# A change to a kernel

A Trainium2 kernel in raw Bass. Each change is traced through the code before it is run; then its result is given, and at the end why.

## The inputs

The reference program's inputs, by name, type and shape:

~~~text
x: float32 [6250, 256]
src: int32 [200000]
dst: int32 [200000]
L0_gnn_W: float32 [256, 256]
L0_gnn_att_src: float32 [4, 64]
L0_gnn_att_dst: float32 [4, 64]
L0_mix_W_qkv: float32 [256, 768]
L0_mix_b_qkv: float32 [768]
L0_mix_W_out: float32 [256, 256]
L0_mix_b_out: float32 [256]
L0_ffn_Wr: float32 [256, 8]
L0_ffn_br: float32 [8]
L0_ffn_W1: float32 [8, 256, 256]
L0_ffn_b1: float32 [8, 256]
L0_ffn_g1: float32 [8, 256]
L0_ffn_be1: float32 [8, 256]
L0_ffn_m1: float32 [8, 256]
L0_ffn_v1: float32 [8, 256]
L0_ffn_W2: float32 [8, 256, 256]
L0_ffn_b2: float32 [8, 256]
L0_ffn_g2: float32 [8, 256]
L0_ffn_be2: float32 [8, 256]
L0_ffn_m2: float32 [8, 256]
L0_ffn_v2: float32 [8, 256]
L0_ffn_Wo: float32 [8, 256, 256]
L0_ffn_bo: float32 [8, 256]
~~~

## The kernel

This version passes the check below. Parts that the changes do not touch are left out, as marked.

~~~python
from contextlib import ExitStack
import numpy as np
import concourse.bass as bass
from concourse import mybir
ALU = mybir.AluOpType
ACT = mybir.ActivationFunctionType
AX = mybir.AxisListType.X
F32 = mybir.dt.float32
BF16 = mybir.dt.bfloat16
I32 = mybir.dt.int32
I16 = mybir.dt.int16
P = 128
N, D = 6250, 256
HEADS, HD = 4, 64
NB = -(-N // P)
NPAD = NB * P
EDGES = 200000
CH = 4
GE = CH * P
NG = -(-EDGES // GE)
NX = NB - 1
SV = 8
NS = -(-(NG + NX) // SV)
NVT = 448
VT = NVT // P + 1
NGP = NG + 1
IT = -(-NGP * CH // P)
LROWS = NVT
ROWS = max(NGP, IT * P * P // GE)
RING, PACE = 16, 2
IDX = 9
XB, PB = 3, 4
NODST = 7000
BIG = 1.0e34
HC = HD + 1
RW = HEADS * HC
TW = RW + HEADS
AW = RW + 2 * HEADS
MW = 2 * D + 2
E, LN_EPS, BN_EPS, DIV_EPS, NORM_EPS = 8, 1e-5, 1e-3, 1e-7, 1e-12
IB = 7
NI = NB // IB
IN_ = IB * P
HN = IN_ // 2
SLOPE = 0.2
ONE = 1
KP = -(-NB // 2)
PRE = 4
FIN = KP - PRE
C_ID, C_IOTA, C_VALID, C_BOUND, C_THR, C_W = 0, P, 2 * P, 2 * P + NB, 2 * P + NB + 1, 2 * P + NB + 2
def bc(ap, axis, n):
    a = ap.unsqueeze(axis)
    shape = list(a.shape)
    shape[axis] = n
    return a.to_broadcast(shape)
def settle(eng, sem):
    eng.sem_inc(sem, 1)
class Mem:
    sems = []
    def __init__(self, nc, ctx):
        self.nc, self.ctx, self.counts = nc, ctx, []
    def sb(self, name, shape, dt=F32):
        return self.ctx.enter_context(self.nc.sbuf_tensor(name, shape, dt))
    def ps(self, name, shape, dt=F32):
        return self.ctx.enter_context(self.nc.psum_tensor(name, shape, dt))
    def sem(self, name):
        Mem.sems.append(self.nc.alloc_semaphore(name=name))
        return Mem.sems[-1]
    def count(self, name):
        self.counts.append(self.sem(name))
        return self.counts[-1]
    @staticmethod
    def clear(nc):
        nc.clear_and_free_semaphores(Mem.sems)
        nc.all_engine_barrier()
        Mem.sems = []
# ... lines 77 to 95 left out
def prepare(nc, io, dr, K):
    with ExitStack() as ctx:
        m = Mem(nc, ctx)
        W = Given(m, io, K)
# ... lines 100 to 151 left out
        def whole(c):
            return slice(c * IB, (c + 1) * IB)
        def nodes(ap, b, n):
            return ap[b * P:(b + n) * P, :].rearrange("(j p) c -> p j c", p=P)
# ... lines 156 to 158 left out
                def turned(c):
                    sp.dma_start(xt7[c % XB][:].rearrange("p j k n -> p j (k n)"),
                                 io["xt"][whole(c)].rearrange("j p c -> p j c")).then_inc(xt_in[c % XB], 16)
                def plain(c):
                    sp.dma_start(x7[c % XB][:], nodes(io["x"], c * IB, IB)).then_inc(x_in[c % XB], 16)
# ... lines 164 to 212 left out
                def count_blocks():
                    pe.wait_ge(ones_set, 1)
                    pe.wait_ge(reached_d, 1)
                    pe.matmul(ps_g[:, 0:NVT], ones[:], reached[:], start=True, stop=True).then_inc(summed, 1)
                def sum_columns():
                    pe.wait_ge(wraw_d, 1)
                    for kh in range(2):
                        mm = pe.matmul(ps_s[:, 0:AW], ones[:], wcat[:, kh, :], start=(kh == 0), stop=(kh == 1))
                    mm.then_inc(wsum_d, 1)
                def turn_groups():
                    pe.wait_ge(groups_d, 1)
                    for t in range(VT):
                        pe.transpose(ps_g[0:rows[t], t * P:(t + 1) * P], grp[:, t * P:t * P + rows[t]], ident).then_inc(gt_d, 1)
# ... lines 226 to 247 left out
                def sum_keys_queries():
                    pe.wait_ge(qk_ready, 1)
                    pe.wait_ge(wvt_ready, 1)
                    for i, w in enumerate((K.wq, K.wk)):
                        for kh in range(2):
                            mm = pe.matmul(ps_g[:, i * D:(i + 1) * D], ones[:], w[:, kh, :], start=(kh == 0), stop=(kh == 1))
                    mm.then_inc(qk_summed, 1)
# ... lines 255 to 266 left out
                def sum_values():
                    pe.wait_ge(wvo_out, 1)
                    for kh in range(2):
                        mm = pe.matmul(ps_s[:, 0:D], ones[:], K.wvo[:, kh, :], start=(kh == 0), stop=(kh == 1))
                    mm.then_inc(wvo_summed, 1)
# ... lines 272 to 293 left out
                def root(c):
                    act.wait_ge(var_d, c + 1)
                    act.activation(K.rs[:, 0, whole(c)], var[:, whole(c)], ACT.Sqrt).then_inc(std_d, 1)
                def row(c, j):
                    b = c * IB + j
                    if j == 0:
                        act.wait_ge(rstd_d, c + 1)
                    act.wait_ge(proj_d, b + 1)
                    act.activation(K.acc[:, b, :], ps_p[b % PB][:, 0:AW], ACT.Copy, scale=K.rs[:, 1, b:b + 1]).then_inc(rows_d, 1)
                def store(k):
                    lo, hi = parts[k]
                    act.wait_ge(acc_ones, k + 1)
                    act.dma_start(nodes(dr["table"], lo, hi - lo), K.acc[:, lo:hi, 0:TW]).then_inc(table_stored, 16)
                def lists_out(t):
                    r = rows[t]
                    act.wait_ge(last_t, t + 1)
                    act.copy(K.last[:, t * GE:t * GE + r * CH].rearrange("p (v j) -> p j v", j=CH),
                             ps_l[:, 0:GE].rearrange("p (j v) -> p j v", j=CH)[:, :, 0:r]).then_inc(lastc_d, 1)
# ... lines 312 to 329 left out
                def link(ins):
                    steps[0] += 1
                    ins.then_inc(dch, 1)
                    dve.wait_ge(dch, steps[0])
# ... lines 334 to 344 left out
                def rstd(c):
                    dve.wait_ge(std_d, c + 1)
                    dve.reciprocal(K.rs[:, 1, whole(c)], K.rs[:, 0, whole(c)]).then_inc(rstd_d, 1)
# ... lines 348 to 366 left out
                def less_mean(w, sums, done):
                    dve.scalar_tensor_tensor(w, bc(sums, 1, 2), -1.0 / D, w, ALU.mult, ALU.add).then_inc(done, 1)
# ... lines 369 to 384 left out
                def indices():
                    dve.wait_ge(gt_d, VT)
                    for t in range(VT):
                        link(dve.tensor_copy(gidx[0:rows[t], t:t + 1], ps_g[0:rows[t], t * P:t * P + 1]))
                    dve.engine_nop().then_inc(gidx_d, 1)
                def breaks():
                    link(dve.memset(same[:, 0:1], 0.0))
                    link(dve.tensor_tensor(same[:, 1:NVT], blkf[:, 1:NVT], blkf[:, 0:NVT - 1], ALU.is_equal))
                    link(dve.memset(same[:, 0:NVT:SV], 0.0))
                    link(dve.tensor_scalar(same[:], same[:], -1.0, BIG, ALU.add, ALU.mult))
                    link(dve.tensor_copy(K.brk[:], bc(same[:].rearrange("p (s v) -> p s v", v=SV), 2, HEADS)))
# ... lines 396 to 433 left out
                def centred():
                    dve.engine_nop().then_inc(qk_ready, 1)
                    dve.engine_nop().then_inc(bq_ready, 1)
                    dve.tensor_copy(bvr[:], bc(bvc[:], 2, P)).then_inc(bvr_ready, 1)
# ... lines 438 to 440 left out
                        dve.engine_nop().then_inc(var_ready, 1)
                        return
                    dve.wait_ge(std_ready, 1)
                    link(dve.reciprocal(std[:], std[:]))
                    link(dve.tensor_tensor(K.bns[:], bnp[:, 2:4, :], std[:], ALU.mult))
                    link(dve.tensor_tensor(bnp[:, 0:2, :], bnp[:, 0:2, :], bnp[:, 6:8, :], ALU.subtract))
                    link(dve.tensor_tensor(bnp[:, 0:2, :], bnp[:, 0:2, :], K.bns[:], ALU.mult))
                    link(dve.tensor_tensor(K.bnb[:], bnp[:, 0:2, :], bnp[:, 4:6, :], ALU.add))
                def value_weights():
                    dve.wait_ge(wv_turned, 1)
                    dve.tensor_copy(wvt[:].rearrange("p c a b -> p (c a b)"), ps_g[:]).then_inc(wvt_ready, 1)
                def keys_queries():
                    dve.wait_ge(qk_summed, 1)
                    for i, w in enumerate((K.wq, K.wk)):
                        less_mean(w[:], ps_g[:, i * D:(i + 1) * D], dch)
                        steps[0] += 1
                    dve.wait_ge(dch, steps[0])
                def folded():
                    dve.wait_ge(wvo, 1)
                    dve.tensor_copy(K.wvo[:], ps_s[:].rearrange("p (a b) -> p a b", b=D)).then_inc(wvo_out, 1)
                    dve.wait_ge(bvw, 1)
                    link(dve.tensor_copy(K.bvw[:], ps_r[:, 0:D]))
                    link(dve.tensor_tensor(K.cb[:], K.bvw[:], bout[:], ALU.add))
                    dve.wait_ge(wvo_summed, 1)
                    dve.wait_ge(wvo_out, 1)
                    less_mean(K.wvo[:], ps_s[:, 0:D], wvo_out)
                    dve.wait_ge(wvo_out, 2)
                link(dve.memset(wcat[:, :, HD:RW:HC], 0.0))
                dve.memset(ones[:], 1.0).then_inc(ones_set, 1)
                dve.memset(xrows[:, :, GE:GE + 1], 0).then_inc(rows_set, 1)
                dve.memset(lastf[:, GE - 1:GE], 1.0).then_inc(last_d, 1)
                reach()
                gat_columns()
                stat(0)
                dve.wait_ge(wsum_d, 1)
                less_mean(wcat[:], ps_s[:, 0:AW], wcat_d)
                rstd(0)
                groups()
                stat(1)
                indices()
                freed()
                rstd(1)
                stat(2)
                centre(0)
                rstd(2)
                casts(0)
                breaks()
                stat(3)
                centre(1)
                rstd(3)
                centred()
                spreads(0)
                casts(1)
                value_weights()
                batch_norms(0)
                stat(4)
                rstd(4)
                spreads(1)
                casts(2)
                stat(5)
                rstd(5)
                spreads(2)
                casts(3)
                stat(6)
                words()
                rstd(6)
                spreads(3)
                keys_queries()
                folded()
                batch_norms(1)
ATTEND_COUNTS = """
    hot_built dst_scaled segments_done asrc_turned fmax_done fmax_turned tails_done max_summed state_loaded gone_done sv_done max_with_state
    running_max state_saved old_shifted old_done fold_z fold_leaky fold_arg fold_done hot_turned hot_t_done looked_up score_z score_leaky score_less
    score_capped weights_done values_copied q_turned q_squared q_fourth mix_products mix_copied hot_widened max_joined tail_first tail_second
    tail_third pair_parts max_shifted max_leaky y_done y_summed acc_scaled acc_done asrc_packed iota_set weights_spread fold_spread groups_landed
    k_products k_biased k_squared k_less k_scales k_normed k_sums_done k_sums_added k_columns_added one_set k_rooted kv_products kv_done root_bounded
    root_turned kv_shifted first_small1 first_small2 first_root first_small3 first_base diagonals""".split()
def attend(nc, io, dr, K):
    with ExitStack() as ctx:
        m = Mem(nc, ctx)
        xg = K.xg
        OCT = 8
        idx = [m.sb(f"idx{k}", [P, OCT * CH], I32) for k in range(IDX)]
        idx_in = [m.sem(f"idx_in{k}") for k in range(IDX)]
        hot = [m.sb(f"hot{q}", [P, SV, CH, P], BF16) for q in range(2)]
        hotw = [m.sb(f"hotw{q}", [P, CH, P]) for q in range(2)]
        hot_t = m.sb("hot_t", [P, SV, CH * P], BF16)
        y = [m.sb(f"y{q}", [P, CH, RW]) for q in range(2)]
        dlist = m.sb("dlist", [HEADS * SV, GE], I32)
        dbig = m.sb("dbig", [HEADS * SV, GE])
        step_ = m.sb("seg_step", [HEADS * SV, GE])
        asrc = m.sb("asrc", [P, CH, HEADS, SV])
        fmax = m.sb("fmax", [HEADS * SV, GE])
        tails = m.sb("tails", [P, 2, SV, CH, HEADS])
        tail = m.sb("tail", [P, SV, CH, 3 * HEADS + 1], BF16)
        pair_rest = m.sb("pair_rest", [P, 2, HEADS * SV])
        pair = m.sb("pair", [P, 3, 2 * HEADS, SV], BF16)
        st = m.sb("st", [P, 4 + 3 * HEADS * SV])
        sv_ = m.sb("sv", [P, HEADS * SV])
        gone = m.sb("gone", [P, SV])
        zz = m.sb("zz", [P, 4, HEADS * SV])
        fo = m.sb("fo", [P, HEADS * SV])
        sc = m.sb("sc", [P, SV * CH * HEADS])
        w = m.sb("w", [P, SV * CH, HEADS])
        ps_t, ps_fml, ps_q, ps_v = (m.ps(n, [P, 512]) for n in ("ps_at", "ps_fml", "ps_q", "ps_v"))
        NM = 3 * HEADS + 1
        FF, FM = CH * HEADS * SV, CH * HEADS * SV + SV * NM
        ps_f, ps_m, ps_l = ps_fml[:, 0:FF], ps_fml[:, FF:FM], ps_fml[:, FM:FM + SV * CH * 2 * HEADS]
        iota = ps_v[:, 0:P]
        w_v = ps_v[:, P:P + SV * CH * HEADS].rearrange("p (c h) -> p c h", h=HEADS)
        fo_v = ps_v[:, P + SV * CH * HEADS:P + SV * CH * HEADS + HEADS * SV]
        xb = m.sb("xb", [P, 2, D])
        kn, kk = m.sb("kn", [P, 2, D]), m.sb("kk", [P, MW])
        xnk = m.sb("xnk", [P, 2, D])
        ats = m.sb("k_xn_sums", [P, 2, D])
        diag = [ats[:, 0, q * P:(q + 1) * P] for q in range(2)]
        std, rstd = K.rs[:, 0, :], K.rs[:, 1, :]
        ks, col, root = m.sb("ks", [P, 4, 2]), m.sb("k_sums", [P, 4]), m.sb("k_root", [P, 4])
        one = m.sb("one", [P, 1])
        small = m.sb("small_a", [P, 6, IB])
        first_in = m.sem("first_nodes_in")
        q2t, q4t, mixed = kn[:, 0, :].rearrange("p (k n) -> p k n", n=P), kn[:, 1, :].rearrange("p (k n) -> p k n", n=P), kk
        xb_in, mix_out, xk_in, xn_in, xr_in = m.sem("xb_in"), K.mix_out, m.sem("xk_in"), m.sem("xn_in"), m.sem("x_rows_in")
        bq_in = m.sem("bq_in")
        ps_o = [m.ps(f"ps_o{i}", [P, 2 * CH * P], BF16) for i in range(2)]
        ps_y = [m.ps(f"ps_y{i}", [P, 512]) for i in range(2)]
        got = [m.sem(f"gathered{q}") for q in range(2)]
        settled, settled_act = K.att["settled_a"], K.att["settled_act"]
        dl_in = m.sem("dlist_in")
        (hot_d, dbig_d, step_d, at_d, fmax_d, ft_d, tail_d, sm_d, loaded, gone_d, sv_d, mx_d, run_d,
         saved, old1, old_d, z_d, lk_d, fa_d, fo_d, ho_d, ht_d, look_d, s1_d, s2_d, s3_d, s4_d, w_d,
         vo_d, qt_d, q2_d, q4_d, mix_d, mixc_d, hotw_d, msum_d, tp1_d, tp2_d, tp3_d, pp_d, z1_d, lk1_d,
         y_d, py_d, sc_d, acc_d, as_d, iota_d, wv_d, fov_d, landed,
         k_d, kb_d, k2_d, kr1_d, kr_d, kn_d, ka_d, kas_d, col_d, one_d, root_d, kv_d, kvs_d, lim_d, rec_d, kv1_d,
         fq1_d, fq2_d, froot_d, fq3_d, base_d, dg_d) = (K.att[n] for n in ATTEND_COUNTS)
        SN, S0, S1, S2 = 1, 1, 1 + HEADS * SV, 1 + 2 * HEADS * SV
        def hv(t, at):
            return t[:, at:at + HEADS * SV].rearrange("p (h v) -> p h v", v=SV)
        def following(q, i, n):
            return 1 - q, i + q, lambda k: n(k) + k
        def steps(body):
            for s in range(NS):
                body(s % 2, s // 2, lambda k, s=s: s * k)
        def pair_at(s):
            return PRE + s if s < FIN else None
        def mixes(s):
            n, double = s - FIN - 1, NB - (NS - FIN - 1)
            if n < 0:
                return ()
            return (2 * n, 2 * n + 1) if n < double else (n + double,)
        def visits_in(s):
            return min(SV, NG + NX - s * SV)
        def seen(s):
            return s * SV
        def first_bank(p):
            return (ps_y[1], ps_t)[p % 2]
        assert sum(map(visits_in, range(NS))) == NG + NX
        def width(p):
            return min(2, NB - 2 * p)
        assert sum(len(mixes(s)) for s in range(NS)) == NB and mixes(NS - 1)[-1] == NB - 1
        FREE = (NS - 1)
        assert FREE * SV - NX >= NG + 1 - RING // 2
        with nc.Block() as block:
            @block.gpsimd
            def _(pool):
                def octet(q, o, first):
                    pool.wait_ge(idx_in[o % IDX], 16 * (o // IDX) + 16)
                    settle(pool, settled)
                    for u in range(min(OCT, NG - o * OCT)):
                        if u % PACE == 0:
                            free = pool.value_load(K.freed[0:1, bass.ds(o * (OCT // PACE) + u // PACE, 1)],
                                                   min_val=ONE, max_val=ONE + NG + NX)
                            pool.wait_ge(y_d, free)
                            settle(pool, settled)
                        for j in range(CH):
                            if j == CH - 1 and not (first and u == 0):
                                pool.wait_ge(got[(u - 1) % 2], o * (16 * CH * OCT // 2) + 16 * CH * ((u - 1) // 2 + 1))
                                pool.sem_inc(landed, 1)
                            c = u * CH + j
                            pool.indirect_dma_start(
                                xg[:, q * OCT + u, j, :], None, dr["table"],
                                bass.IndirectOffsetOnAxis(ap=idx[o % IDX][:, c:c + 1], axis=0)).then_inc(got[u % 2], 16)
                for o in range(NGP // OCT):
                    octet(o % 2, o, o == 0)
                pool.wait_ge(got[(NG - 1) % 2], 16 * CH * ((NG + 1) // 2))
                pool.sem_inc(landed, 1)
                for c in K.exp.values():
                    pool.sem_inc(c, ONE)
                pool.sem_inc(K.exp["hidden_done"], 4)
            @block.sync
            def _(sp):
                def rows_in(q, i, n):
                    sp.wait_ge(dbig_d, ONE + n(1) + 1)
                    for h in range(HEADS):
                        sp.dma_start(dlist[h * SV:(h + 1) * SV, :],
                                     dr["dst"][bass.ds(n(SV), SV), :]).then_inc(dl_in, 16)
                def turned_in(p):
                    sp.wait_ge(k_d, ONE + p)
                    sp.dma_start(xb[:, 0:width(p), :], io["xt"][2 * p:2 * p + width(p)].rearrange("j p c -> p j c")).then_inc(xk_in, 16)
                def plain_in(p):
                    sp.wait_ge(ka_d, ONE + p)
                    sp.dma_start(xnk[:, 0:width(p), :], io["x"][2 * p * P:(2 * p + width(p)) * P, :]
                                 .rearrange("(j p) c -> p j c", p=P)).then_inc(xn_in, 16)
                def block_in(b):
                    sp.wait_ge(k_d, ONE + KP)
                    sp.wait_ge(ka_d, ONE + KP)
                    sp.wait_ge(qt_d, ONE + b)
                    sp.dma_start(xnk[:, b % 2, :], io["x"][b * P:(b + 1) * P, :]).then_inc(xr_in, 16)
                    sp.dma_start(xb[:, 0, :], io["xt"][b]).then_inc(xb_in, 16)
                def mixed_out(b):
                    sp.wait_ge(mixc_d, ONE + b + 1)
                    sp.dma_start(dr["mix"][b * P:(b + 1) * P, :], mixed[:]).then_inc(mix_out, 16)
                def sources_in(o):
                    if o >= IDX:
                        sp.wait_ge(landed, ONE + (o - IDX + 1) * OCT)
                    sp.dma_start(idx[o % IDX][:], io["src"][o]).then_inc(idx_in[o % IDX], 16)
                def body(q, i, n):
# ... lines 658 to 669 left out
                    if n(1) == FREE:
                        sp.wait_ge(mix_out, 16 + 16 * IB)
                        sp.wait_ge(y_d, ONE + FREE * SV)
                        sp.dma_start(K.t7, dr["mix"][0:IN_, :].rearrange("(j p) c -> p j c", p=P)).then_inc(first_in, 16)
                    for b in mixes(n(1)):
# ... lines 675 to 677 left out
                for o in range(IDX):
                    sources_in(o)
                turned_in(0)
                plain_in(0)
                sp.wait_ge(dbig_d, ONE + 1)
                for h in range(HEADS):
                    sp.dma_start(dlist[h * SV:(h + 1) * SV, :], dr["dst"][0:SV, :]).then_inc(dl_in, 16)
                for p in range(PRE):
                    turned_in(p + 1)
                    plain_in(p + 1)
                steps(body)
                sp.wait_ge(mix_out, 16 + 16 * NB)
                sp.wait_ge(first_in, 16)
            @block.scalar
            def _(act):
                def scaled(q, i, n):
                    act.wait_ge(dl_in, n(16 * HEADS) + 16 * HEADS)
                    act.wait_ge(step_d, ONE + n(2))
                    act.mul(dbig[:], dlist[:], BIG).then_inc(dbig_d, 1)
                def visits(n):
                    words = []
                    for k in range(2):
                        words.append(nc.values_load(K.slot[0:1, bass.ds(n(2) + k, 1)], engines=[act.engine], min_val=0, max_val=(1 << 16) - 1,
                                                    skip_runtime_bounds_check_because="four slots of four bits"))
                        yield
                    need = []
                    for v in (visits_in(n(1)) - 2, visits_in(n(1)) - 1):
                        need.append(act.value_load(K.need[0:1, bass.ds(n(SV) + v, 1)], min_val=ONE + 1, max_val=ONE + NGP))
                        yield
                    slot = [nc.s_assert_within(act.snap((words[v // 4] >> (4 * (v % 4))) & (RING - 1)), 0, RING - 1,
                                               skip_runtime_bounds_check_because="four bits") for v in range(SV)]
                    for v in range(SV):
                        act.to_reg(slot[v])
                        if v % 4 == 3:
                            ahead["step"] = slot, need
                            yield
                def turned(p, n):
                    act.wait_ge(ho_d, ONE + n(SV // 2) + (p + 1))
                    act.copy(hot_t[:, 2 * p:2 * p + 2, :].rearrange("p v n -> p (v n)"), ps_o[p % 2][:]).then_inc(ht_d, 1)
                def body(q, i, n):
                    slot, need = ahead["step"]
                    act.wait_ge(at_d, ONE + n(CH))
                    act.wait_ge(s1_d, ONE + n(1))
                    for v in range(SV):
                        if v in (0, visits_in(n(1)) - 1):
                            act.wait_ge(landed, need[v > 0])
                            settle(act, settled_act)
                        pick = act.copy(asrc[:, :, :, v], xg[:, bass.ds(slot[v], 1), :, RW:TW].rearrange("p o j h -> p (o j) h"))
                    pick.then_inc(as_d, 1)
                    act.wait_ge(look_d, ONE + n(1))
                    for p in range(2):
                        turned(p, n)
                    keyed, blocks = pair_at(n(1)), mixes(n(1))
                    if keyed is not None:
                        square(keyed)
                    if n(1) == FIN:
                        act.wait_ge(col_d, ONE + KP)
                        act.activation(root[:, 0:2], col[:, 2:4], ACT.Sqrt).then_inc(root_d, 1)
                    if blocks:
                        fourth(blocks[0])
                    if len(blocks) == 2:
                        diagonal(blocks[1])
                    if FIN <= n(1) < NS - 1:
                        diagonal(mixes(n(1) + 1)[0])
                    for p in range(2, SV // 2):
                        turned(p, n)
                    if keyed is not None:
                        normed(keyed)
                    for v in range(2):
                        widen(v, q, n)
                    if blocks:
                        mix_copy(blocks[0])
                    act.wait_ge(fa_d, ONE + n(1) + 1)
                    act.wait_ge(acc_d, ONE + seen(n(1)))
                    act.activation(fo[:], zz[:, 3, :], ACT.Exp).then_inc(fo_d, 1)
                    if n(1) < NS - 1:
                        scaled(*following(q, i, n))
                    act.wait_ge(s4_d, ONE + n(1) + 1)
                    act.activation(w[:], sc[:].rearrange("p (c h) -> p c h", h=HEADS), ACT.Exp).then_inc(w_d, 1)
                    for v in range(visits_in(n(1))):
                        if v >= 2:
                            widen(v, q, n)
                        if 1 <= v <= 6 and n(1) < NS - 1:
                            if v == 1:
                                after = visits(following(q, i, n)[2])
                            next(after)
                        if v == visits_in(n(1)) - 1 < 6 and n(1) < NS - 1:
                            for _ in after:
                                pass
                        if len(blocks) == 2 and v == 0:
                            fourth(blocks[1])
                        if v == 0 and n(1) == NS - 1:
                            act.wait_ge(first_in, 16)
                            act.activation(small[:, 2, :].unsqueeze(2), K.t7[:, :, D + 1:D + 2], ACT.Sqrt).then_inc(froot_d, 1)
                        if len(blocks) == 2 and v == 3:
                            mix_copy(blocks[1])
                def square(p):
                    bank = first_bank(p) if p < PRE else ps_q
                    act.wait_ge(kb_d, ONE + p + 1)
                    for k in range(width(p)):
                        at = bank[:, k * D:(k + 1) * D]
                        sq = act.activation(at, at, ACT.Square, accum_out=ks[:, 0, k:k + 1])
                    sq.then_inc(k2_d, 1)
                def normed(p):
                    bank = first_bank(p) if p < PRE else ps_q
                    act.wait_ge(kr_d, ONE + p + 1)
                    act.wait_ge(ka_d, ONE + p)
                    for k in range(width(p)):
                        at = bank[:, k * D:(k + 1) * D]
                        act.activation(kn[:, k, :], at, ACT.Copy, scale=ks[:, 3, k:k + 1])
                        sq = act.activation(kk[:, k * D:(k + 1) * D], at, ACT.Square, scale=ks[:, 2, k:k + 1])
                    sq.then_inc(kn_d, 1)
                def fourth(b):
                    act.wait_ge(qt_d, ONE + b + 1)
                    act.wait_ge(mix_d, ONE + b)
                    act.wait_ge(mix_out, b * 16 + 16)
                    act.activation(q2t[:].rearrange("p k n -> p (k n)"), ps_q[:, 0:D], ACT.Square).then_inc(q2_d, 1)
                    act.wait_ge(q2_d, ONE + b + 1)
                    act.activation(q4t[:], q2t[:], ACT.Square).then_inc(q4_d, 1)
                    act.activation(mixed[:, D + 2:MW], ps_q[:, D:2 * D], ACT.Copy, scale=rstd[:, b:b + 1]).then_inc(vo_d, 1)
                def diagonal(b):
                    act.wait_ge(kv_d, ONE + 1)
                    if b > 1:
                        act.wait_ge(qt_d, ONE + b - 1)
                    act.activation(diag[b % 2], K.cst[:, C_ID:C_ID + P], ACT.Copy, scale=std[:, b:b + 1]).then_inc(dg_d, 1)
                def mix_copy(b):
                    act.wait_ge(mix_d, ONE + b + 1)
                    act.copy(mixed[:, 0:D + 2], ps_q[:, 0:D + 2]).then_inc(mixc_d, 1)
                def widen(v, q, n):
                    act.wait_ge(hot_d, ONE + n(4) + 4)
                    act.wait_ge(py_d, ONE + seen(n(1)) + max(v - 1, 0))
                    act.copy(hotw[v % 2][:], hot[q][:, v, :, :]).then_inc(hotw_d, 1)
                ahead = {}
                for _ in visits(lambda k: 0):
                    pass
                scaled(0, 0, lambda k: 0)
                square(0)
                for p in range(PRE):
                    normed(p)
                    if p + 1 < PRE:
                        square(p + 1)
                steps(body)
            @block.tensor
            def _(pe):
                ident = K.cst[:, C_ID:C_ID + P]
                def turn(p, q, n):
                    pe.wait_ge(hot_d, ONE + n(4) + 4)
                    pe.wait_ge(ht_d, ONE + n(SV // 2) + max(p - 1, 0))
                    for v in (2 * p, 2 * p + 1):
                        for j in range(CH):
                            at = (v % 2 * CH + j) * P
                            mm = pe.transpose(ps_o[p % 2][:, at:at + P], hot[q][:, v, j, :], K.cstb[:, 0:P])
                    mm.then_inc(ho_d, 1)
                def body(q, i, n):
                    pe.wait_ge(fmax_d, ONE + n(1))
                    pe.wait_ge(as_d, ONE + n(1) + 1)
                    for j in range(CH):
                        pe.transpose(ps_t[0:HEADS * SV, j * P:(j + 1) * P],
# ... lines 836 to 872 left out
                    if keyed is not None:
                        pe.wait_ge(acc_d, ONE + seen(n(1)))
                        gram(keyed)
                    if len(blocks) == 2:
                        queries(blocks[1])
                    for v in range(visits_in(n(1))):
                        pe.wait_ge(hotw_d, ONE + seen(n(1)) + (v + 1))
                        pe.wait_ge(y_d, ONE + seen(n(1)) + (v + 1))
                        pe.wait_ge(acc_d, ONE + seen(n(1)) + max(v - 1, 0))
                        for j in range(CH):
                            mm = pe.matmul(ps_y[v % 2][:, 0:RW], hotw[v % 2][:, j, :], y[v % 2][:, j, :],
                                           start=(j == 0), stop=(j == CH - 1))
                        mm.then_inc(py_d, 1)
                        if len(blocks) == 2 and v == 1:
                            mix(blocks[1])
# ... lines 888 to 956 left out
            def _(dve):
                dve.memset(st[:], 0.0).then_inc(gone_d, 1)
                dve.wait_ge(gone_d, ONE + 1)
                dve.tensor_copy(iota, K.cst[:, C_IOTA:C_IOTA + P]).then_inc(iota_d, 1)
                dve.wait_ge(iota_d, ONE + 1)
                flat = HEADS * SV
                def build(part, q, at):
                    k = SV // 4
                    if at == NVT * CH:
                        return
                    rel = K.rel[:, bass.ds(at + part * (k * CH), k * CH)]
                    dve.tensor_tensor(hot[q][:, part * k:(part + 1) * k, :, :].rearrange("p v j n -> p (v j) n"),
                                      bc(iota, 1, k * CH), bc(rel, 2, P), ALU.is_equal).then_inc(hot_d, 1)
# ... lines 970 to 985 left out
                def shift(n):
                    dve.wait_ge(dbig_d, ONE + n(1) + 2)
                    dve.memset(step_[:, 0:1], 0.0).then_inc(step_d, 1)
                    dve.tensor_tensor(step_[:, 1:GE], dbig[:, 0:GE - 1], dbig[:, 1:GE], ALU.subtract).then_inc(step_d, 1)
                def body(q, i, n):
# ... lines 991 to 995 left out
                    for v in range(SV):
                        dve.tensor_copy(st[:, S1:S1 + 2 * flat].rearrange("p (s v) -> p s v", v=SV)[:, :, v:v + 1],
                                        K.acc[:, bass.ds(blk[v], 1), RW:AW].rearrange("p o s -> p s o")).then_inc(loaded, 1)
                    dve.wait_ge(loaded, ONE + n(SV) + SV)
                    for _ in split(1, st[:, S2:S2 + flat], n):
                        pass
                    last = K.last[:, bass.ds(n(SV * CH), SV * CH)].rearrange("p (v j) -> p v j", j=CH)
                    dve.wait_ge(sm_d, ONE + n(1))
                    dve.tensor_copy(tail[:, :, :, 3 * HEADS], last).then_inc(tail_d, 1)
                    dve.wait_ge(step_d, ONE + n(2) + 2)
                    dve.wait_ge(at_d, ONE + n(CH) + CH)
                    dve.tensor_tensor_scan(fmax[:], step_[:], ps_t[0:flat, :], -BIG, ALU.add, ALU.max).then_inc(fmax_d, 1)
                    dve.wait_ge(ft_d, ONE + n(CH) + CH)
                    kept = ps_f[:, 0:CH * flat].rearrange("p (j h v) -> p h v j", h=HEADS, v=SV)
                    parts = [tail[:, :, :, k * HEADS:(k + 1) * HEADS] for k in range(3)]
                    dve.tensor_tensor(parts[0].rearrange("p v j h -> p h v j"), kept, bc(last, 1, HEADS), ALU.mult).then_inc(tp1_d, 1)
                    dve.tensor_tensor(tails[:, 0].rearrange("p v j h -> p h v j"), kept, bc(last, 1, HEADS), ALU.mult).then_inc(tail_d, 1)
                    dve.wait_ge(tp1_d, ONE + n(1) + 1)
                    dve.wait_ge(tail_d, ONE + n(2) + 2)
                    dve.tensor_tensor(tails[:, 1], tails[:, 0], parts[0], ALU.subtract).then_inc(msum_d, 1)
                    dve.wait_ge(msum_d, ONE + n(2) + 1)
                    dve.tensor_copy(parts[1], tails[:, 1]).then_inc(tp2_d, 1)
                    dve.wait_ge(tp2_d, ONE + n(1) + 1)
                    dve.tensor_tensor(parts[2], tails[:, 1], parts[1], ALU.subtract).then_inc(tp3_d, 1)
                    keyed = pair_at(n(1))
                    if keyed is not None:
                        bias(keyed)
                    dve.wait_ge(hotw_d, ONE + seen(n(1)))
                    if n(1) < NS - 1:
                        build(1, *nxt)
                    dve.wait_ge(sm_d, ONE + n(1) + 1)
                    pm = ps_m[:, 0:SV * NM].rearrange("p (v s) -> p v s", s=NM)
                    dve.tensor_reduce(zz[:, 2, :].rearrange("p (h v) -> p h v", v=SV),
                                      pm[:, :, 0:3 * HEADS].rearrange("p v (k h) -> p h v k", h=HEADS), AX, ALU.add).then_inc(msum_d, 1)
                    dve.tensor_scalar(gone[:].unsqueeze(2), pm[:, :, NM - 1:NM], -1.0, BIG, ALU.add, ALU.mult).then_inc(gone_d, 1)
                    dve.wait_ge(gone_d, ONE + n(1) + 2)
                    dve.wait_ge(msum_d, ONE + n(2) + 2)
                    dve.tensor_tensor(sv_[:].rearrange("p (h v) -> p h v", v=SV), hv(zz[:, 2, :], 0),
                                      bc(gone[:], 1, HEADS), ALU.add).then_inc(sv_d, 1)
                    dve.wait_ge(sv_d, ONE + n(1) + 1)
                    dve.tensor_tensor(sv_[:], sv_[:], st[:, S1:S1 + flat], ALU.max).then_inc(mx_d, 1)
                    dve.wait_ge(mx_d, ONE + n(1) + 1)
                    brk = K.brk[:, bass.ds(n(1), 1), :, :].rearrange("p o h v -> p (o h v)")
                    dve.tensor_tensor_scan(st[:, SN:SN + flat], brk, sv_[:], -BIG, ALU.add, ALU.max).then_inc(run_d, 1)
                    dve.wait_ge(run_d, ONE + n(1) + 1)
                    def save(v):
                        dve.wait_ge(saved, ONE + seen(n(1)) + v)
                        dve.tensor_scalar(K.acc[:, bass.ds(blk[v], 1), RW:TW].rearrange("p o s -> p s o"),
                                          hv(st, SN)[:, :, v:v + 1], 1.0, None, ALU.mult).then_inc(saved, 1)
                    dve.tensor_tensor(zz[:, 1, :], st[:, SN:SN + flat], st[:, S2:S2 + flat], ALU.add).then_inc(z1_d, 1)
                    dve.tensor_tensor(zz[:, 0, :], st[:, SN - 1:SN - 1 + flat], brk, ALU.add).then_inc(old1, 1)
                    dve.wait_ge(z1_d, ONE + n(1) + 1)
                    dve.scalar_tensor_tensor(zz[:, 1, :], zz[:, 1, :], SLOPE, zz[:, 1, :], ALU.mult, ALU.max).then_inc(lk1_d, 1)
                    dve.wait_ge(old1, ONE + n(1) + 1)
                    dve.tensor_tensor(zz[:, 0, :], zz[:, 0, :], st[:, S1:S1 + flat], ALU.max).then_inc(old_d, 1)
                    dve.wait_ge(lk1_d, ONE + n(1) + 1)
                    link = split(0, zz[:, 1, :], n)
                    next(link)
                    dve.wait_ge(old_d, ONE + n(1) + 1)
                    dve.tensor_tensor(zz[:, 0, :], zz[:, 0, :], st[:, S2:S2 + flat], ALU.add).then_inc(z_d, 1)
                    next(link)
                    dve.wait_ge(z_d, ONE + n(1) + 1)
                    dve.scalar_tensor_tensor(zz[:, 0, :], zz[:, 0, :], SLOPE, zz[:, 0, :], ALU.mult, ALU.max).then_inc(lk_d, 1)
                    next(link)
                    dve.wait_ge(lk_d, ONE + n(1) + 1)
                    dve.wait_ge(fo_d, ONE + n(1))
                    dve.tensor_tensor(zz[:, 3, :], zz[:, 0, :], zz[:, 1, :], ALU.subtract).then_inc(fa_d, 1)
                    next(link)
                    if keyed is not None:
                        scales(keyed)
                    for v in range(visits_in(n(1))):
                        save(v)
                    if n(1) < NS - 1:
                        build(2, *nxt)
                    dve.wait_ge(look_d, ONE + n(1) + 1)
                    lk = ps_l[:, 0:SV * CH * 2 * HEADS].rearrange("p (v j s) -> p v j s", j=CH, s=2 * HEADS)
                    scv = sc[:].rearrange("p (v j h) -> p v j h", j=CH, h=HEADS)
                    dve.wait_ge(w_d, ONE + n(1))
                    dve.tensor_tensor(scv, asrc[:].rearrange("p j h v -> p v j h"), lk[:, :, :, HEADS:2 * HEADS], ALU.add).then_inc(s1_d, 1)
                    dve.wait_ge(s1_d, ONE + n(1) + 1)
                    dve.scalar_tensor_tensor(sc[:], sc[:], SLOPE, sc[:], ALU.mult, ALU.max).then_inc(s2_d, 1)
                    dve.wait_ge(s2_d, ONE + n(1) + 1)
                    dve.tensor_tensor(scv, scv, lk[:, :, :, 0:HEADS], ALU.subtract).then_inc(s3_d, 1)
                    dve.wait_ge(s3_d, ONE + n(1) + 1)
                    dve.tensor_scalar(sc[:], sc[:], 0.0, None, ALU.min).then_inc(s4_d, 1)
                    dve.wait_ge(fo_d, ONE + n(1) + 1)
                    dve.tensor_copy(fo_v, fo[:]).then_inc(fov_d, 1)
                    dve.wait_ge(w_d, ONE + n(1) + 1)
                    dve.tensor_copy(w_v, w[:]).then_inc(wv_d, 1)
                    dve.wait_ge(wv_d, ONE + n(1) + 1)
                    dve.wait_ge(fov_d, ONE + n(1) + 1)
                    last_visit = visits_in(n(1))
                    for v in range(last_visit + 1):
                        if v < last_visit:
                            dve.wait_ge(py_d, ONE + seen(n(1)) + max(v - 1, 0))
                            dve.tensor_tensor(y[v % 2][:].rearrange("p j (h c) -> p j h c", c=HC),
                                              xg[:, bass.ds(slot[v], 1), :, 0:RW].rearrange("p o j (h c) -> p (o j) h c", c=HC),
                                              bc(w_v[:, v * CH:(v + 1) * CH, :], 3, HC), ALU.mult).then_inc(y_d, 1)
                        if v == 1 and n(1) < NS - 1:
                            after = visits(following(q, i, n)[2])
                            build(3, *nxt)
                            next(after)
                            build(0, *nxt)
                            for _ in range(3):
                                next(after)
                        elif v == 1:
                            first_scales()
                            first_bases(0, 3)
                        elif v == 2 and n(1) == NS - 1:
                            first_bases(3, 5)
                        elif v == 3 and n(1) == NS - 1:
                            first_bases(5, IB)
                        elif 2 <= v <= 6 and n(1) < NS - 1:
                            next(after)
                        if v == last_visit and n(1) < NS - 1:
                            shift(following(q, i, n)[2])
                        if v > 0:
                            scale(v - 1, blk[v - 1], n)
                            if v == 1 and keyed is not None:
                                dve.wait_ge(py_d, ONE + seen(n(1)) + 1)
                                columns(keyed)
                            add_up(v - 1, blk[v - 1], n)
                        if v == 2 and keyed is not None:
                            sums_up(keyed)
                        if v == 2 and n(1) == FIN:
                            values()
                def first_scales():
                    dve.wait_ge(first_in, 16)
                    dve.tensor_tensor(small[:, 0, :], rstd[:, 0:IB], rstd[:, 0:IB], ALU.mult).then_inc(fq1_d, 1)
                    dve.wait_ge(fq1_d, ONE + 1)
                    dve.tensor_tensor(small[:, 3, :].unsqueeze(2), K.t7[:, :, D:D + 1], small[:, 0, :].unsqueeze(2), ALU.mult).then_inc(fq1_d, 1)
                    dve.wait_ge(fq1_d, ONE + 2)
                    dve.tensor_scalar(small[:, 3, :], small[:, 3, :], DIV_EPS, None, ALU.add).then_inc(fq1_d, 1)
                    dve.wait_ge(fq1_d, ONE + 3)
                    dve.reciprocal(small[:, 4, :], small[:, 3, :]).then_inc(fq2_d, 1)
                    dve.wait_ge(fq2_d, ONE + 1)
                    dve.tensor_tensor(small[:, 4, :], small[:, 4, :], small[:, 0, :], ALU.mult).then_inc(fq2_d, 1)
                    dve.wait_ge(fq2_d, ONE + 2)
                    dve.wait_ge(froot_d, ONE + 1)
                    dve.tensor_tensor(small[:, 5, :], small[:, 2, :], small[:, 4, :], ALU.mult).then_inc(fq1_d, 1)
                    dve.wait_ge(fq1_d, ONE + 4)
                    dve.tensor_scalar(small[:, 3, :], small[:, 5, :], NORM_EPS, None, ALU.max).then_inc(fq3_d, 1)
                    dve.wait_ge(fq3_d, ONE + 1)
                    dve.reciprocal(small[:, 2, :], small[:, 3, :]).then_inc(fq3_d, 1)
                    dve.wait_ge(fq3_d, ONE + 2)
                    dve.tensor_tensor(small[:, 5, :], small[:, 2, :], small[:, 4, :], ALU.mult).then_inc(fq3_d, 1)
                    dve.wait_ge(fq3_d, ONE + 3)
                def first_bases(lo, hi):
                    for j in range(lo, hi):
                        dve.scalar_tensor_tensor(K.yb[0][:, j, :], K.t7[:, j, 0:D], small[:, 5, j:j + 1], K.t7[:, j, D + 2:MW],
                                                 ALU.mult, ALU.add).then_inc(base_d, 1)
                def bias(p):
                    n = width(p)
                    dve.wait_ge(k_d, ONE + p + 1)
                    bank = first_bank(p) if p < PRE else ps_q
                    for k in range(n):
                        at = bank[:, k * D:(k + 1) * D]
                        biased = dve.scalar_tensor_tensor(at, at, rstd[:, 2 * p + k:2 * p + k + 1], K.bk[:], ALU.mult, ALU.add)
                    biased.then_inc(kb_d, 1)
                def scales(p):
                    n = width(p)
                    dve.wait_ge(k2_d, ONE + p + 1)
                    dve.tensor_scalar(ks[:, 1, 0:n], ks[:, 0, 0:n], DIV_EPS, None, ALU.add).then_inc(kr1_d, 1)
                    dve.wait_ge(kr1_d, ONE + 2 * p + 1)
                    last = 2 * p + n == NB
# ... lines 1161 to 1196 left out
                def split(k, src, n):
                    part = [pair[:, t, k * HEADS:(k + 1) * HEADS, :].rearrange("p h v -> p (h v)") for t in range(3)]
                    rest, done = pair_rest[:, k, :], 8 if k == 0 else 4
                    yield dve.tensor_copy(part[0], src).then_inc(pp_d, 1)
                    dve.wait_ge(pp_d, ONE + n(8) + (done - 3))
                    yield dve.tensor_tensor(rest, src, part[0], ALU.subtract).then_inc(pp_d, 1)
                    dve.wait_ge(pp_d, ONE + n(8) + (done - 2))
                    yield dve.tensor_copy(part[1], rest).then_inc(pp_d, 1)
                    dve.wait_ge(pp_d, ONE + n(8) + (done - 1))
                    yield dve.tensor_tensor(part[2], rest, part[1], ALU.subtract).then_inc(pp_d, 1)
                def sums(blk):
                    return K.acc[:, bass.ds(blk, 1), 0:RW].rearrange("p o (h c) -> p (o h) c", c=HC)
                def scale(v, blk, n):
                    dve.wait_ge(acc_d, ONE + seen(n(1)) + v)
                    dve.tensor_tensor(sums(blk), sums(blk), bc(hv(fo_v, 0)[:, :, v], 2, HC), ALU.mult).then_inc(sc_d, 1)
                def add_up(v, blk, n):
                    dve.wait_ge(sc_d, ONE + seen(n(1)) + (v + 1))
                    dve.wait_ge(py_d, ONE + seen(n(1)) + (v + 1))
                    dve.tensor_tensor(sums(blk), sums(blk), ps_y[v % 2][:, 0:RW].rearrange("p (h c) -> p h c", c=HC), ALU.add).then_inc(acc_d, 1)
                ahead = {}
                for _ in visits(lambda k: 0):
# ... lines 1218 to 1229 left out
EXPERT_COUNTS = """
# ... lines 1231 to 1235 left out
def experts(nc, io, dr, K):
    with ExitStack() as ctx:
# ... lines 1238 to 1255 left out
        QD = P // 4
# ... lines 1257 to 1259 left out
        S = K.exp
        HALF = (IB + 1) // 2
        NPR = 2 * IB
        HB = 8
        FIRST_BIAS = {1: (0,), 3: (1,), 4: (2,), 5: (3,), 6: (4, 5, 6, 7)}
        LATER_BIAS = {1: (3,), 5: (4,), 6: (5, 6, 7)}
        EARLY = 3
        def biases(g, e):
            return (FIRST_BIAS if g == 0 else LATER_BIAS).get(e, ())
        def biased_before(g, e):
            return (EARLY if g else 0) + sum(len(biases(g, k)) for k in range(e))
# ... lines 1271 to 1278 left out
        with nc.Block() as block:
# ... lines 1280 to 1313 left out
                def node(k, q, t, before):
                    pass
                def router(q):
                    for j in range(IB):
                        pe.wait_ge(S["node_reads"], ONE + (IB + j if j == 0 else IB + j - 1))
                        for kh in range(2):
                            mm = pe.matmul(ps_n[(IB + j) % 2][:, 0:E], zt[q][:, kh, j * P:(j + 1) * P], K.wr[:, kh, :], start=(kh == 0), stop=(kh == 1))
                        mm.then_inc(S["node_products"], 1)
# ... lines 1322 to 1364 left out
            def _(act):
                def product(k, j, t):
                    act.wait_ge(S["node_products"], ONE + t(NPR) + ((k - 3) * IB + j + 1))
                def node(k, q, t, before):
# ... lines 1369 to 1374 left out
                    elif k == 6:
                        act.wait_ge(S["lg_less"], ONE + t(1) + 1)
                        act.activation(lg[:], lg[:], ACT.Exp).then_inc(S["lg_exp"], 1)
                def turned(q, t, lo, hi):
                    for j in range(lo, hi):
                        product(3, j, t)
                        act.copy(zt[q][:, :, j * P:(j + 1) * P], ps_n[j % 2][:, 0:D].rearrange("p (k n) -> p k n", n=P)).then_inc(S["node_reads"], 1)
# ... lines 1382 to 1406 left out
                def step(name, t, ins):
                    ins.then_inc(S[name], 1)
                    dve.wait_ge(S[name], ONE + t(1) + (0 if name.startswith("q_small") or name == "rstd_done_e" else 1))
                def gat(j, t):
                    dve.tensor_tensor(q7[:, j, :].rearrange("p (h c) -> p h c", c=HD),
                                      K.acc[:, t(IB) + j, 0:RW].rearrange("p (h c) -> p h c", c=HC)[:, :, 0:HD],
                                      bc(den[:, j, :], 2, HD), ALU.mult).then_inc(S["gat_done"], 1)
                def shares(t):
                    at = slice(t(IB), t(IB) + IB)
                    step("den_done", t, dve.reciprocal(den[:].unsqueeze(3), K.acc[:, at, 0:RW].rearrange("p j (h c) -> p j h c", c=HC)[:, :, :, HD:HC]))
# ... lines 1417 to 1515 left out
                def less_max(t):
                    step("lg_max", t, dve.tensor_reduce(small[:, 3, :], lg[:], AX, ALU.max))
                    dve.tensor_tensor(lg[:], lg[:], bc(small[:, 3, :], 2, E), ALU.subtract).then_inc(S["lg_less"], 1)
                def weights(q, t):
                    dve.wait_ge(S["lg_exp"], ONE + t(1) + 1)
                    step("lg_sum", t, dve.tensor_reduce(small[:, 4, :], lg[:], AX, ALU.add))
                    step("lg_rec", t, dve.reciprocal(small[:, 6, :], small[:, 4, :]))
                    dve.tensor_tensor(wts[q][:], lg[:], bc(small[:, 6, :], 2, E), ALU.mult).then_inc(S["wts_done"], 1)
# ... lines 1524 to 1530 left out
                def bias(b, q, t):
                    dve.wait_ge(bo_in, 16)
                    dve.wait_ge(S["biased"], ONE + t(E * IB) + b * IB)
                    for j in range(IB):
                        dve.scalar_tensor_tensor(yb[q][:, j, :], bo[:, b, :], wts[q][:, j, b:b + 1], yb[q][:, j, :],
                                                 ALU.mult, ALU.add).then_inc(S["biased"], 1)
# ... lines 1537 to 1554 left out
def graph_layer(nc, io):
    with ExitStack() as ctx:
        m = Mem(nc, ctx)
        Mem.sems = []
        dr = {"dst": nc.dram_tensor("list_dst", [LROWS, GE], I32).ap(),
              "table": nc.dram_tensor("edge_table", [NPAD, TW], F32).ap(),
              "bq": nc.dram_tensor("bq_row", [D], F32).ap(),
              "mix": nc.dram_tensor("mix_rows", [NPAD, MW], F32).ap()}
# ... lines 1563 to 1592 left out
            def room(at, size, form, **sizes):
                return ring[:, at:at + size].rearrange(form, **sizes)
# ... lines 1595 to 1605 left out
def kernel(**inputs):
# ... lines 1607 to 1609 left out
    def rows(w):
        return np.ascontiguousarray(w.reshape(2, P, -1).transpose(1, 0, 2))
    def expert_rows(w):
        return np.ascontiguousarray(w.reshape(E, 2, P, D).transpose(2, 1, 0, 3))
    def channels(v):
        return v.reshape(E, 2, P).transpose(2, 0, 1).reshape(P, 2 * E)
    def edges(v, fill):
        out = np.full(ROWS * GE, fill, v.dtype)
        out[:EDGES] = v
        return out.reshape(ROWS, GE)
# ... lines 1620 to 1640 left out
    io = {k: nc.dram_tensor(f"in_{k}", v.shape, mybir.dt.from_np(v.dtype), kind="ExternalInput").ap()
          for k, v in given.items()}
    io["out"] = nc.dram_tensor("out_x", (NPAD, D), F32, kind="ExternalOutput").ap()
# ... lines 1644 to 1647 left out
~~~

## The check

Each version is built for the chip and then run in the instruction-level simulator with its race detector on. The run must end, and the outputs must be finite and agree with the reference within bounds. A version can fail by a data race, a semaphore race, a deadlock, NaN or inf, wrong values, a read of memory that it has not written, or a refusal by the build. The simulator fills memory that was never written with NaN and refuses most reads of bytes that still belong to an earlier tile.

## Change 1, to the kernel above

~~~diff
--- before.py
+++ after.py
@@ -512,7 +512,7 @@
     hot_built dst_scaled segments_done asrc_turned fmax_done fmax_turned tails_done max_summed state_loaded gone_done sv_done max_with_state
     running_max state_saved old_shifted old_done fold_z fold_leaky fold_arg fold_done hot_turned hot_t_done looked_up score_z score_leaky score_less
     score_capped weights_done values_copied q_turned q_squared q_fourth mix_products mix_copied hot_widened max_joined tail_first tail_second
-    tail_third pair_parts max_shifted max_leaky y_done y_summed acc_scaled acc_done asrc_packed iota_set weights_spread fold_spread groups_landed
+    tail_third pair_parts max_shifted max_leaky y_done y_summed acc_scaled acc_done asrc_packed iota_set groups_landed
     k_products k_biased k_squared k_less k_scales k_normed k_sums_done k_sums_added k_columns_added one_set k_rooted kv_products kv_done root_bounded
     root_turned kv_shifted first_small1 first_small2 first_root first_small3 first_base diagonals""".split()
 def attend(nc, io, dr, K):
@@ -539,9 +539,7 @@
         sv_ = m.sb("sv", [P, HEADS * SV])
         gone = m.sb("gone", [P, SV])
         zz = m.sb("zz", [P, 4, HEADS * SV])
-        fo = m.sb("fo", [P, HEADS * SV])
         sc = m.sb("sc", [P, SV * CH * HEADS])
-        w = m.sb("w", [P, SV * CH, HEADS])
         ps_t, ps_fml, ps_q, ps_v = (m.ps(n, [P, 512]) for n in ("ps_at", "ps_fml", "ps_q", "ps_v"))
         NM = 3 * HEADS + 1
         FF, FM = CH * HEADS * SV, CH * HEADS * SV + SV * NM
@@ -570,7 +568,7 @@
         (hot_d, dbig_d, step_d, at_d, fmax_d, ft_d, tail_d, sm_d, loaded, gone_d, sv_d, mx_d, run_d,
          saved, old1, old_d, z_d, lk_d, fa_d, fo_d, ho_d, ht_d, look_d, s1_d, s2_d, s3_d, s4_d, w_d,
          vo_d, qt_d, q2_d, q4_d, mix_d, mixc_d, hotw_d, msum_d, tp1_d, tp2_d, tp3_d, pp_d, z1_d, lk1_d,
-         y_d, py_d, sc_d, acc_d, as_d, iota_d, wv_d, fov_d, landed,
+         y_d, py_d, sc_d, acc_d, as_d, iota_d, landed,
          k_d, kb_d, k2_d, kr1_d, kr_d, kn_d, ka_d, kas_d, col_d, one_d, root_d, kv_d, kvs_d, lim_d, rec_d, kv1_d,
          fq1_d, fq2_d, froot_d, fq3_d, base_d, dg_d) = (K.att[n] for n in ATTEND_COUNTS)
         SN, S0, S1, S2 = 1, 1, 1 + HEADS * SV, 1 + 2 * HEADS * SV
@@ -749,11 +747,11 @@
                         mix_copy(blocks[0])
                     act.wait_ge(fa_d, ONE + n(1) + 1)
                     act.wait_ge(acc_d, ONE + seen(n(1)))
-                    act.activation(fo[:], zz[:, 3, :], ACT.Exp).then_inc(fo_d, 1)
+                    act.activation(fo_v, zz[:, 3, :], ACT.Exp).then_inc(fo_d, 1)
                     if n(1) < NS - 1:
                         scaled(*following(q, i, n))
                     act.wait_ge(s4_d, ONE + n(1) + 1)
-                    act.activation(w[:], sc[:].rearrange("p (c h) -> p c h", h=HEADS), ACT.Exp).then_inc(w_d, 1)
+                    act.activation(w_v, sc[:].rearrange("p (c h) -> p c h", h=HEADS), ACT.Exp).then_inc(w_d, 1)
                     for v in range(visits_in(n(1))):
                         if v >= 2:
                             widen(v, q, n)
@@ -1079,11 +1077,7 @@
                     dve.wait_ge(s3_d, ONE + n(1) + 1)
                     dve.tensor_scalar(sc[:], sc[:], 0.0, None, ALU.min).then_inc(s4_d, 1)
                     dve.wait_ge(fo_d, ONE + n(1) + 1)
-                    dve.tensor_copy(fo_v, fo[:]).then_inc(fov_d, 1)
                     dve.wait_ge(w_d, ONE + n(1) + 1)
-                    dve.tensor_copy(w_v, w[:]).then_inc(wv_d, 1)
-                    dve.wait_ge(wv_d, ONE + n(1) + 1)
-                    dve.wait_ge(fov_d, ONE + n(1) + 1)
                     last_visit = visits_in(n(1))
                     for v in range(last_visit + 1):
                         if v < last_visit:
~~~

### Trace

1. The diff, hunk by hunk.
   - ATTEND_COUNTS loses `weights_spread` and `fold_spread`.
   - SBUF tensors `fo` [128, 32] and `w` [128, 32, 4] go.
   - The unpacked names `wv_d` and `fov_d` go.
   - ScalarE's first Exp now writes `fo_v` (bank `ps_v`), still incrementing `fo_d`. Its second Exp now writes `w_v` (bank `ps_v`), still incrementing `w_d`.
   - VectorE loses two copies into `ps_v` and the waits on `wv_d` and `fov_d`.

2. Constants.
   - NG = ceil(200000/512) = 391, NB = 49, NX = 48, and NG + NX = 439.
   - NS = ceil(439/8) = 55. `visits_in` is 8 for steps 0 to 53 and 439 - 432 = 7 for step 54.
   - `ps_v` is [128, 512] fp32, which is 2 KiB per partition, or one bank. In it `iota` is columns 0:128, `w_v` is 128:256 and `fo_v` is 256:288. All three share one bank and all four quadrants.

3. Do the name list and the unpacking still line up? The text order around the cut was `iota_set weights_spread fold_spread groups_landed`, matching `iota_d, wv_d, fov_d, landed`. Two names leave each side at the same place, so the tail (`k_products` to `k_d`, and so on) keeps its pairing. No printed line still uses `wv_d`, `fov_d`, `fo[:]` or `w[:]` as the removed tensors. The lines 836-872 and 888-956 are unseen.

4. Are the new outputs legal? ScalarE may write PSUM with a 4-byte dtype, by the Trainium skill's PSUM page, and `ps_v` is F32. Shapes: `fo_v` [128, 32] against `zz[:, 3, :]` [128, 32]; `w_v` [128, 32, 4] against `sc` rearranged to [128, 32, 4]. The columns stay inside one bank. SBUF use only shrinks. Legal.

5. Do the reads of the bytes follow the writes? `scale` reads `hv(fo_v, 0)` and the `y` multiply reads `w_v`. Before both, VectorE keeps `dve.wait_ge(fo_d, ONE + n(1) + 1)` and `dve.wait_ge(w_d, ONE + n(1) + 1)`, and those counts are raised by the very instructions that now write the bytes. Step 0 needs ONE + 1 = 2, step 20 needs 22 and step 54 needs 56. Every read has its writer, so nothing unwritten is read.

6. Are old values overwritten too early? The Exp into `fo_v` at step s follows `act.wait_ge(acc_d, ONE + seen(n(1)))`. At step 1 that is 1 + 8, so all eight `add_up` of step 0 are done, and each of them waited for its `scale` through `sc_d`. The Exp into `w_v` waits for `s4_d` at ONE + s + 1. VectorE issues that `min` after the whole visit loop of step s - 1, and its queue is strict FIFO; moreover, the `py_d` waits in `add_up` cover the matmuls that needed those `y` products. The bytes themselves are safe.

7. Bytes are not the only unit here. The Trainium skill's PSUM page says two engines on one bank and quadrant at once collide even on disjoint columns, reads included, and that accesses should be guarded by bank. Before the change every printed access of `ps_v` was VectorE's: the `iota` copy and the `iota` reads, the two copies, and the reads of `fo_v` and `w_v`. Now ScalarE writes into the bank too. Which VectorE accesses can stand beside those writes?

8. The Exp into `w_v` first. It starts after `s4_d`. After the instruction that increments `s4_d`, VectorE's next printed lines are the waits on `fo_d` and `w_d`, and the second is met only by that Exp's completion. The VectorE accesses of `ps_v` before it, `build(1)` and `build(2)`, precede the `min` in the queue, with the chain `s1_d` to `s4_d` between. No VectorE access of the bank can overlap the Exp into `w_v`.

9. Now the Exp into `fo_v`. ScalarE's conditions are `fa_d` at ONE + s + 1 and `acc_d` at ONE + 8s. At step 0 these are 2 and 1. VectorE raises `fa_d` with `dve.tensor_tensor(zz[:, 3, :], zz[:, 0, :], zz[:, 1, :], ALU.subtract).then_inc(fa_d, 1)`. After that line VectorE runs `next(link)`, `scales(keyed)` if there is a pair, eight `save(v)`, and then `if n(1) < NS - 1: build(2, *nxt)`.

10. What does `build(2, ...)` touch? `dve.tensor_tensor(hot[q][...], bc(iota, 1, k * CH), bc(rel, 2, P), ALU.is_equal)`, with `iota = ps_v[:, 0:P]` and k = 2. It reads the 128 `iota` columns 8 times, on 128 partitions, from the bank that ScalarE writes at columns 256:288.

11. Does any line between force an order? The `save` waits are on `saved`, raised by VectorE itself. The last `link` element waits on `pp_d`, also VectorE's. `scales` waits on `k2_d`, raised by ScalarE's `square`, which stands in ScalarE's program before the Exp, so it does not wait for the Exp; part of `scales` is left out, but from step FIN = 25 - 4 = 21 on `pair_at` is None and it does not run at all. `fo_d` at this step's count, ONE + s + 1, is waited for only after `s4_d`, beyond `build(2)`. In the other direction, ScalarE does not wait for the `hot_d` of `build(2)` before this Exp: `widen` at step s needs ONE + 4s + 4, the parts built for the current step, not the next.

12. Runs by hand. At step 30, with no pair, ScalarE may start the Exp as soon as `fa_d` reaches 32, while VectorE is in the saves or in `build(2)` for step 31. The exact `nxt` is in left-out lines, but the early return in `build` needs `at == NVT * CH` = 1792, against 55 * 32 = 1760 for one past the last step. At step 54 the guard removes `build(2)`, and the conflict with it; steps 0 to 53 have it.

13. Other `build` calls: part 1 precedes the subtraction that raises `fa_d` on the same queue, with waits between, and parts 3 and 0 stand after the `fo_d` and `w_d` waits. Those are ordered against both Exps. Only part 2 is exposed.

14. Deadlock is unlikely, since the cut removes each wait with its increment. Values would be right were the bank free of the collision. The finding is an unordered ScalarE write and VectorE read of one PSUM bank and its quadrants, present in each of steps 0 to 53, so the race detector should meet it at the first step. Forecast: a data race by PSUM bank conflict between the Exp into `fo_v` and the `iota` read of `build(2)`.

Verdict before the run: it fails with a data race (chance of passing: 6 in 100).

### Result

The version failed with a data race.

~~~text
PsumBankConflict: PSUM bank conflict (core 0): DVE READ(ps_v) and the earlier Activation WRITE(ps_v) both use PSUM bank 3, partitions 0-31, and nothing orders them: the earlier instruction is Activation instruction #119 and engine DVE is only synchronized with Activation instructions through #110.
Prior Instruction I-9744 : ACT Activation wait:S[acc_done]>=1 out=[dt.float32@ps_v_set+256:[[512, 128], [1, 32]]] in=[dt.float32@zz_set+96:[[128, 128], [1, 32]], 0, 1, 0] func=ActivationFunctionType.Exp  update:S[fold_done]++1
Current Instruction I-35013 : DVE TensorTensor out=[dt.bfloat16@hot1_set+2048:[[4096, 128], [1, 1024]]] in=[dt.float32@ps_v_set:[[512, 128], [0, 8], [1, 128]], dt.bfloat16@tables_set+48:[[5376, 128], [1, 8], [0, 128]]] op=AluOpType.is_equal  update:S[hot_built]++1
~~~

## Trying a fix

Steps 9 to 12 found it: I-9744 is the Exp into `fo_v` (`ps_v` from 256), I-35013 the `iota` read of `build(2)`, bank 3. VectorE knows ScalarE through #110, the Exp is #119. The `fo_d` wait must precede `build(2)`; moving it keeps the direct write.

~~~diff
--- before.py
+++ after.py
@@ -1064,4 +1064,5 @@
                     for v in range(visits_in(n(1))):
                         save(v)
+                    dve.wait_ge(fo_d, ONE + n(1) + 1)
                     if n(1) < NS - 1:
                         build(2, *nxt)
@@ -1077,5 +1078,4 @@
                     dve.wait_ge(s3_d, ONE + n(1) + 1)
                     dve.tensor_scalar(sc[:], sc[:], 0.0, None, ALU.min).then_inc(s4_d, 1)
-                    dve.wait_ge(fo_d, ONE + n(1) + 1)
                     dve.wait_ge(w_d, ONE + n(1) + 1)
                     last_visit = visits_in(n(1))
~~~

`fo_d` at ONE + s + 1 is raised only by the Exp of step s, so `build(2)` now starts after that write, and the later reads of `fo_v` stay behind the same wait. The Exp needs `fa_d` and earlier `acc_d`, both raised before the moved wait. The risk is a circular wait through left-out TensorE lines that need `s1_d` to `s4_d` of this step; that is unlikely. The Exp into `w_v` remains fenced by `s4_d` and `w_d`. Chance of passing: 88 in 100.

The patched version passed the check.

The pass confirms that no conflict is left between the Exp into `fo_v` and `build(2)`, and that the left-out TensorE lines close no circular wait; the patched version was not run on a chip. The patch cures the fault and keeps both direct writes. It gives up the overlap of this Exp with `build(2)` and with the `sc` chain up to the `min`. In the last step, which has no `build(2)`, the earlier wait is more order than needed. Issuing `build(2)` after the `w_d` wait would also order the two, but that was not run, and left-out lines may wait for its `hot_d`.

## Why change 1 failed

The rule is the message's and the Trainium skill's PSUM page's: two engines on one bank and quadrant must be ordered, even at different columns. Before the change ScalarE wrote `fo` in SBUF and the printed accesses of `ps_v` were VectorE's alone, so in the printed lines no two engines met in that bank.

A chip would be exposed as well: the skill page measures overlapping ScalarE writes and VectorE reads as PSUM_COLLISION, with mostly wrong data for the reader, while a write that collides only with a read landed intact. Whether the two overlap in time here is not run.

The trace in hindsight. The forecast was right, and steps 9 to 11 decided it. The message names the pair at the first step, as step 14 expected. Step 8's finding that the Exp into `w_v` is safe fits the patched version, which keeps that write and its waits as the change left them and passes. Steps 11 and 12 touched partly left-out lines (`scales`, `nxt`); the reported write into `hot1`, the other buffer than step 0's own, fits part 2 being built for the next step. The doubt in step 3 about unseen uses of the removed names is settled by the pass, since the patch brings none of them back.

To carry over. When an engine's output moves into a PSUM bank that another engine uses, list every access by the other engine to that bank in the quadrants written, between the writer's release and the reader's wait, whatever columns it touches.
